# Two-layer graph attention kernel: parameter broadcast on the tensor engine, second-layer weight split moved into the first steps, first pair peeled, and unit order changed around the row transposes

A Trainium2 kernel in raw Bass, reviewed for correctness before it was run.

## The reference

~~~python
import numpy as np
import jax
import jax.numpy as jnp
def _softmax(x, axis=-1):
    return jax.nn.softmax(x, axis=axis)
def _gelu(x):
    return jax.nn.gelu(x, approximate=True)
def _silu(x):
    return jax.nn.silu(x)
def _sigmoid(x):
    return jax.nn.sigmoid(x)
def _layernorm(x, axis=-1, eps=1e-05):
    m = jnp.mean(x, axis=axis, keepdims=True)
    v = jnp.var(x, axis=axis, keepdims=True)
    return (x - m) / jnp.sqrt(v + eps)
def _scatter_add(tgt, idx, src, axis=0):
    return tgt.at[idx].add(src)
def _segment_sum(src, seg, n):
    return jax.ops.segment_sum(src, seg, n)
kernel_name = 'mk_adj_preln_d1_adj_r2_6f2ef9'
def setup_inputs(seed: int=0):
    np.random.seed(seed)
    _w = jnp.asarray
    def _rec_inputs():
        import jax
        import jax.numpy as jnp
        _gk = jax.random.key(seed)
        x = -0.0001538 + 1 * jax.random.normal(jax.random.fold_in(_gk, 1), (16, 512, 384), jnp.float32)
        _a = jax.random.bernoulli(jax.random.fold_in(_gk, 2), 0.015625, (16, 512, 512))
        _af = _a.astype(jnp.float32)
        adj = _af
        return (x, adj)
    x, adj = _rec_inputs()
    def _L0_gnn_setup():
        import jax, jax.numpy as jnp
        import numpy as np
        LN_EPS = 1e-12
        def _digcn_forward(hidden_state, adjacency_matrix, Wl, bl, Ws, bs, Wr, br, ln_w, ln_b):
            B, S, D = hidden_state.shape
            temper = jnp.asarray(D, jnp.float32) ** 0.5
            i = jnp.arange(S)
            upper = (i[None, :] > i[:, None]).astype(hidden_state.dtype)
            lower = (i[None, :] < i[:, None]).astype(hidden_state.dtype)
            def layer(h, params):
                wl, b_l, ws, b_s, wr, b_r, g, beta = params
                u = jnp.einsum('bid,bjd->bij', h, h) / temper
                a = jax.nn.softmax(u, axis=-1)
                delta = a * adjacency_matrix
                attn = delta / (jnp.sum(delta, axis=-1, keepdims=True) + 1e-10)
                hl = h @ wl.T + b_l
                hs = h @ ws.T + b_s
                hr = h @ wr.T + b_r
                diag_a = jnp.diagonal(attn, axis1=1, axis2=2)
                ctx = jnp.einsum('bij,bjd->bid', attn * upper, hl) + diag_a[..., None] * hs + jnp.einsum('bij,bjd->bid', attn * lower, hr)
                mean = ctx.mean(-1, keepdims=True)
                var = ctx.var(-1, keepdims=True)
                o = (ctx - mean) / jnp.sqrt(var + LN_EPS) * g + beta
                return (jax.nn.relu(o), None)
            out, _ = jax.lax.scan(layer, hidden_state, (Wl, bl, Ws, bs, Wr, br, ln_w, ln_b))
            return out
        key = jax.random.key(seed)
        ks = jax.random.split(key, 6)
        B, S, D, L = (8, 512, 384, 2)
        scale = (1.0 / D) ** 0.5
        hidden_state = jax.random.normal(ks[0], (B, S, D), jnp.float32)
        adjacency_matrix = (jax.random.uniform(ks[1], (B, S, S)) < 0.05).astype(jnp.float32)
        Wl = jax.random.normal(ks[2], (L, D, D), jnp.float32) * scale
        Ws = jax.random.normal(ks[3], (L, D, D), jnp.float32) * scale
        Wr = jax.random.normal(ks[4], (L, D, D), jnp.float32) * scale
        bl = jnp.zeros((L, D), jnp.float32)
        bs = jnp.zeros((L, D), jnp.float32)
        br = jnp.zeros((L, D), jnp.float32)
        ln_w = jnp.ones((L, D), jnp.float32)
        ln_b = jnp.zeros((L, D), jnp.float32)
        return dict(hidden_state=hidden_state, adjacency_matrix=adjacency_matrix, Wl=Wl, bl=bl, Ws=Ws, bs=bs, Wr=Wr, br=br, ln_w=ln_w, ln_b=ln_b)
    _L0_gnn_all = _L0_gnn_setup()
    _L0_gnn_in = {k: v for k, v in _L0_gnn_all.items() if k in ('Wl', 'bl', 'Ws', 'bs', 'Wr', 'br', 'ln_w', 'ln_b')}
    del _L0_gnn_all
    return {'x': x, 'adj': adj, 'L0_gnn_Wl': _L0_gnn_in['Wl'], 'L0_gnn_bl': _L0_gnn_in['bl'], 'L0_gnn_Ws': _L0_gnn_in['Ws'], 'L0_gnn_bs': _L0_gnn_in['bs'], 'L0_gnn_Wr': _L0_gnn_in['Wr'], 'L0_gnn_br': _L0_gnn_in['br'], 'L0_gnn_ln_w': _L0_gnn_in['ln_w'], 'L0_gnn_ln_b': _L0_gnn_in['ln_b']}
def reference(x, adj, L0_gnn_Wl, L0_gnn_bl, L0_gnn_Ws, L0_gnn_bs, L0_gnn_Wr, L0_gnn_br, L0_gnn_ln_w, L0_gnn_ln_b):
    import jax
    import jax.numpy as jnp
    def _L0_gnn_ref(hidden_state, adjacency_matrix, Wl, bl, Ws, bs, Wr, br, ln_w, ln_b):
        import jax, jax.numpy as jnp
        import numpy as np
        LN_EPS = 1e-12
        def _digcn_forward(hidden_state, adjacency_matrix, Wl, bl, Ws, bs, Wr, br, ln_w, ln_b):
            B, S, D = hidden_state.shape
            temper = jnp.asarray(D, jnp.float32) ** 0.5
            i = jnp.arange(S)
            upper = (i[None, :] > i[:, None]).astype(hidden_state.dtype)
            lower = (i[None, :] < i[:, None]).astype(hidden_state.dtype)
            def layer(h, params):
                wl, b_l, ws, b_s, wr, b_r, g, beta = params
                u = jnp.einsum('bid,bjd->bij', h, h) / temper
                a = jax.nn.softmax(u, axis=-1)
                delta = a * adjacency_matrix
                attn = delta / (jnp.sum(delta, axis=-1, keepdims=True) + 1e-10)
                hl = h @ wl.T + b_l
                hs = h @ ws.T + b_s
                hr = h @ wr.T + b_r
                diag_a = jnp.diagonal(attn, axis1=1, axis2=2)
                ctx = jnp.einsum('bij,bjd->bid', attn * upper, hl) + diag_a[..., None] * hs + jnp.einsum('bij,bjd->bid', attn * lower, hr)
                mean = ctx.mean(-1, keepdims=True)
                var = ctx.var(-1, keepdims=True)
                o = (ctx - mean) / jnp.sqrt(var + LN_EPS) * g + beta
                return (jax.nn.relu(o), None)
            out, _ = jax.lax.scan(layer, hidden_state, (Wl, bl, Ws, bs, Wr, br, ln_w, ln_b))
            return out
        return _digcn_forward(hidden_state, adjacency_matrix, Wl, bl, Ws, bs, Wr, br, ln_w, ln_b)
    h = jnp.maximum(_layernorm(x, axis=-1), 0.0)
    x = x + _L0_gnn_ref(h, adj, L0_gnn_Wl, L0_gnn_bl, L0_gnn_Ws, L0_gnn_bs, L0_gnn_Wr, L0_gnn_br, L0_gnn_ln_w, L0_gnn_ln_b)
    return x
_drawn_inputs = setup_inputs
def setup_inputs(seed=0):
    import zlib
    import numpy as np
    out = dict(_drawn_inputs(seed))
    spreads = {'L0_gnn_bl': (0.0, 0.1),
     'L0_gnn_bs': (0.0, 0.581),
     'L0_gnn_br': (0.0, 0.1),
     'L0_gnn_ln_w': (1.0, 0.2),
     'L0_gnn_ln_b': (0.0, 0.1)}
    factors = {}
    for name, (base, spread) in spreads.items():
        noise = np.random.default_rng([zlib.crc32(name.encode()), seed]).standard_normal(out[name].shape)
        drawn = base * np.exp(spread * noise) if base else spread * noise
        out[name] = jnp.asarray(drawn.astype(out[name].dtype))
    for name, factor in factors.items():
        out[name] = (out[name] * factor).astype(out[name].dtype)
    return out
~~~

## The kernel before

This version passed the check below.

~~~python
from contextlib import ExitStack
import concourse.bass as bass
from concourse import mybir
F32 = mybir.dt.float32
F32R = mybir.dt.float32r
ALU = mybir.AluOpType
ACT = mybir.ActivationFunctionType
P = 128
def build_digcn(nc, x, adj, wl_t, bl, ws_t, bs, wr_t, br, ln_w, ln_b, out):
    n_graphs, n_rows, dim = x.shape
    layers = wl_t.shape[0]
    pairs = n_graphs // 2
    TILES = n_rows // P
    KB = dim // P
    scale = 1.0 / float(dim) ** 0.5
    STEPS = 2 * layers
    assert (TILES, layers) == (4, 2)
    ORDER = ([("P", t, n) for t in range(TILES) for n in range(3)][:-1]
             + [("E", 0), ("P", TILES - 1, 2), ("E", 1)] + [("T", db) for db in range(KB)]
             + [("C", 0), ("E", 2), ("C", 1), ("E", 3), ("C", 2), ("C", 3)])
    ORDER_LAST = [u for u in ORDER if u[0] != "T"]
    UNITS = len(ORDER)
    ROT = 4
    assert (UNITS * STEPS) % ROT == 0
    CREDIT = 8
    FREED0 = CREDIT + KB
    U_FROM = [0, 1, 2, 2]
    off_at = [0, 3 * P]
    ctx = ExitStack()
    with ctx:
        def sb(name, shape, dt=F32):
            return ctx.enter_context(nc.sbuf_tensor(name, shape, dt))
        def sem(name):
            return ctx.enter_context(nc.semaphore(name))
        ident = sb("ident", [P, P])
        tri = sb("tri", [P, 2, P])
        minus_half = sb("minus_half", [P, TILES])
        w_hi = sb("w_hi", [P, layers, KB, 3 * dim], F32R)
        w_lo = sb("w_lo", [P, layers, KB, 3 * dim], F32R)
        w_stage = sb("w_stage", [P, 3 * dim])
        bias = sb("bias", [P, layers, 3, dim])
        gamma = sb("gamma", [P, layers, dim])
        beta = sb("beta", [P, layers, dim])
        x_sb = [sb(f"x_{g}", [P, TILES, dim]) for g in "ab"]
        adj_sb = [sb(f"adj_{g}", [P, TILES, n_rows]) for g in "ab"]
        x_norm = sb("x_norm", [P, TILES, dim])
        ht_hi = sb("ht_hi", [P, 2, KB, n_rows], F32R)
        ht_lo = sb("ht_lo", [P, 2, KB, n_rows], F32R)
        u_off = sb("u_off", [P, 5 * P])
        e_sb = sb("e_sb", [P, TILES, n_rows])
        proj = sb("proj", [P, 2, 2 * dim])
        hw_hi = sb("hw_hi", [P, TILES, 2 * dim], F32R)
        hw_lo = sb("hw_lo", [P, TILES, 2 * dim], F32R)
        hs = sb("hs", [P, TILES, dim])
        et_hi = sb("et_hi", [P, 2, n_rows], F32R)
        et_lo = sb("et_lo", [P, 2, n_rows], F32R)
        dg = sb("dg", [P, 2, 2, 2, P], F32R)
        z = sb("z", [P, TILES, dim])
        diag_junk = sb("diag_junk", [P, TILES, P])
        neg_max = sb("neg_max", [P, TILES])
        z_sum = sb("z_sum", [P, TILES])
        e_sum = sb("e_sum", [P, TILES])
        e_diag = sb("e_diag", [P, TILES])
        den = sb("den", [P, TILES])
        recip = sb("recip", [P, TILES])
        recip_sq = sb("recip_sq", [P, TILES])
        stats = sb("stats", [P, TILES, 6])
        mv = sb("mv", [P, TILES, 2])
        var_eps = sb("var_eps", [P, TILES])
        rstd = sb("rstd", [P, TILES])
        ln_scale = sb("ln_scale", [P, TILES])
        x_stats = sb("x_stats", [P, TILES, 6])
        x_mv = sb("x_mv", [P, TILES, 2])
        x_var_eps = sb("x_var_eps", [P, TILES])
        x_rstd = sb("x_rstd", [P, TILES])
        x_shift = sb("x_shift", [P, TILES])
        u_ps = [ctx.enter_context(nc.psum_tensor(f"u_ps{t}", [P, n_rows], F32)) for t in range(TILES)]
        rot_ps = [ctx.enter_context(nc.psum_tensor(f"rot_ps{t}", [P, n_rows], F32)) for t in range(ROT)]
        u_raw = sem("u_raw")
        u_full = sem("u_full")
        unit_ready = sem("unit_ready")
        off_copied = sem("off_copied")
        exp_done = sem("exp_done")
        hw_hi_done = sem("hw_hi_done")
        hw_lo_done = sem("hw_lo_done")
        x_shift_done = sem("x_shift_done")
        x_norm_done = sem("x_norm_done")
        ht_hi_done = sem("ht_hi_done")
        et_hi_done = sem("et_hi_done")
        max_done = sem("max_done")
        masked = sem("masked")
        diag_done = sem("diag_done")
        recip_done = sem("recip_done")
        bank_freed = sem("bank_freed")
        stats_done = sem("stats_done")
        aggr_done = sem("aggr_done")
        var_done = sem("var_done")
        final_done = sem("final_done")
        dg_done = sem("dg_done")
        centred = sem("centred")
        scale_done = sem("scale_done")
        affine_done = sem("affine_done")
        rstd_done = sem("rstd_done")
        x_rstd_done = sem("x_rstd_done")
        x_stats_done = sem("x_stats_done")
        x_loaded = [sem(f"x_loaded_{g}") for g in "ab"]
        x_first = [sem(f"x_first_{t}") for t in range(TILES)]
        adj_loaded = [sem(f"adj_loaded_{g}") for g in "ab"]
        out_stored = sem("out_stored")
        consts = sem("consts")
        vec_loaded = sem("vec_loaded")
        w_loaded = [sem("w_loaded_even"), sem("w_loaded_odd")]
        w_hi_done = sem("w_hi_done")
        w_lo0_done = sem("w_lo0_done")
        w_lo1_done = sem("w_lo1_done")
        XS = 2 * TILES + 1
        def bank(s, unit):
            return rot_ps[(UNITS * s + unit) % ROT]
        def value(per_step, it, s, count):
            return it * (STEPS * per_step) + (per_step * s + count)
        def ready(it, s, unit):
            return value(UNITS, it, s, KB + unit + 1)
        def freed(it, s, unit):
            return value(UNITS, it, s, FREED0 + unit + 1)
        def all_pairs(eng, body):
            if pairs > 1:
                with eng.Fori(0, pairs - 1) as it:
                    body(it, False)
            body(pairs - 1, True)
        def rows(dram, graph):
            return dram[graph].rearrange("(t p) n -> p t n", p=P)
        w_parts = [wl_t, wr_t, ws_t]
        chunks = [(layer, kb) for layer in range(layers) for kb in range(KB)]
        z_flat = z[:, :, :].rearrange("p t n -> p (t n)")
        w_stages = [w_stage[:, :], z_flat[:, 0:3 * dim]]
        block = ctx.enter_context(nc.Block())
        @block.sync
        def _(sp):
            def load_w(c):
                layer, kb = chunks[c]
                for n, part in enumerate(w_parts):
                    sp.dma_start(w_stages[c % 2][:, n * dim:(n + 1) * dim],
                                 part[layer, kb * P:(kb + 1) * P, :]).then_inc(w_loaded[c % 2], 16)
            for t in range(TILES):
                sp.dma_start(x_sb[0][:, t, :], rows(x, 0)[:, t, :]).then_inc(x_first[t], 16)
            load_w(0)
            load_w(1)
            sp.dma_start(adj_sb[0][:, :, :], rows(adj, 0)).then_inc(adj_loaded[0], 16)
            for tile, vec in ((bias[:, :, 0, :], bl), (bias[:, :, 1, :], br), (bias[:, :, 2, :], bs),
                              (gamma[:, :, :], ln_w), (beta[:, :, :], ln_b)):
                sp.dma_start(tile, vec.partition_broadcast(P)).then_inc(vec_loaded, 16)
            sp.dma_start(x_sb[1][:, :, :], rows(x, 1)).then_inc(x_loaded[1], 16)
            for c in range(2, len(chunks)):
                if c - 2 < KB:
                    sp.wait_ge(w_lo0_done, c - 1)
                else:
                    sp.wait_ge(w_lo1_done, c - 1 - KB)
                load_w(c)
            sp.dma_start(adj_sb[1][:, :, :], rows(adj, 1)).then_inc(adj_loaded[1], 16)
            def pair(it, last):
                for g in range(2):
                    s = 2 + g
                    if not last:
                        sp.wait_ge(masked, value(TILES, it, s, TILES))
                        sp.dma_start(adj_sb[g][:, :, :], rows(adj, it * 2 + (2 + g))).then_inc(adj_loaded[g], 16)
                    for t in range(TILES):
                        sp.wait_ge(final_done, it * (2 * TILES) + (TILES * g + t + 1))
                        sp.dma_start(rows(out, it * 2 + g)[:, t, :], z[:, t, :]).then_inc(out_stored, 16)
                    if not last:
                        sp.dma_start(x_sb[g][:, :, :], rows(x, it * 2 + (2 + g))).then_inc(x_loaded[g], 16)
            all_pairs(sp, pair)
            sp.wait_ge(out_stored, 16 * (n_graphs * TILES + 1))
        @block.tensor
        def _(pe):
            def products(dst, pairs_of_operands, first=True, last=True):
                n = len(pairs_of_operands)
                for m, (a_hi, a_lo, b_hi, b_lo) in enumerate(pairs_of_operands):
                    pe.matmul(dst, a_hi, b_hi, start=first and m == 0, stop=False)
                    pe.matmul(dst, a_hi, b_lo, start=False, stop=False)
                    done = pe.matmul(dst, a_lo, b_hi, start=False, stop=last and m == n - 1)
                return done
            pe.wait_ge(consts, 6)
            pe.wait_ge(x_norm_done, TILES)
            for db in range(KB):
                for t in range(TILES):
                    done = pe.transpose(rot_ps[(db - KB) % ROT][:, t * P:(t + 1) * P],
                                        x_norm[:, t, db * P:(db + 1) * P], ident[:, :])
                done.then_inc(unit_ready, 1)
            pe.wait_ge(bank_freed, FREED0)
            def step(it, s, last):
                order = ORDER_LAST if last and s == STEPS - 1 else ORDER
                def unit(*what):
                    return order.index(what)
                cur, layer = s % 2, s // 2
                a_t = [ht_hi[:, cur], ht_lo[:, cur]]
                def project(t, n):
                    pe.wait_ge(bank_freed, freed(it, s, unit("P", t, n) - ROT))
                    lo, hi = t * P, (t + 1) * P
                    cols = slice(n * dim, (n + 1) * dim)
                    products(bank(s, unit("P", t, n))[:, 0:dim],
                             [(a_t[0][:, kb, lo:hi], a_t[1][:, kb, lo:hi],
                               w_hi[:, layer, kb, cols], w_lo[:, layer, kb, cols])
                              for kb in range(KB)]).then_inc(unit_ready, 1)
                def transpose_h(db):
                    src = z if s in (1, 2) else x_norm
                    pe.wait_ge(bank_freed, freed(it, s, unit("T", db) - ROT))
                    for t in range(TILES):
                        done = pe.transpose(bank(s, unit("T", db))[:, t * P:(t + 1) * P],
                                            src[:, t, db * P:(db + 1) * P], ident[:, :])
                    done.then_inc(unit_ready, 1)
                def transpose_e(i):
                    pe.wait_ge(masked, value(TILES, it, s, i + 1))
                    pe.wait_ge(bank_freed, freed(it, s, unit("E", i) - ROT))
                    for j in range(TILES):
                        done = pe.transpose(bank(s, unit("E", i))[:, j * P:(j + 1) * P],
                                            e_sb[:, i, j * P:(j + 1) * P], ident[:, :])
                    done.then_inc(unit_ready, 1)
                def attend(i):
                    pe.wait_ge(bank_freed, freed(it, s, max(unit("E", i), unit("C", i) - ROT)))
                    dst = bank(s, unit("C", i))[:, 0:dim]
                    for m, j in enumerate(j for j in range(TILES) if j != i):
                        if i == 0:
                            pe.wait_ge(hw_lo_done, value(TILES, it, s, j + 1))
                        cols = slice((j < i) * dim, ((j < i) + 1) * dim)
                        products(dst, [(et_hi[:, i % 2, j * P:(j + 1) * P], et_lo[:, i % 2, j * P:(j + 1) * P],
                                        hw_hi[:, j, cols], hw_lo[:, j, cols])], first=m == 0, last=False)
                    pe.wait_ge(dg_done, value(2 * TILES, it, s, 2 * (i + 1)))
                    products(dst, [(dg[:, i % 2, 0, n, :], dg[:, i % 2, 1, n, :],
                                    hw_hi[:, i, n * dim:(n + 1) * dim], hw_lo[:, i, n * dim:(n + 1) * dim])
                                   for n in range(2)], first=False).then_inc(unit_ready, 1)
                pe.wait_ge(bank_freed, value(UNITS, it, s, FREED0 + ORDER.index(("T", KB - 1)) + 1 - UNITS))
                for t in range(TILES):
                    lo, hi = t * P, (t + 1) * P
                    left = U_FROM[t] * P
                    products(u_ps[t][:, left:n_rows],
                             [(a_t[0][:, kb, lo:hi], a_t[1][:, kb, lo:hi],
                               a_t[0][:, kb, left:n_rows], a_t[1][:, kb, left:n_rows])
                              for kb in range(KB)]).then_inc(u_raw, 1)
                if s == 0:
                    pe.wait_ge(w_lo0_done, KB)
                if s == 2:
                    pe.wait_ge(w_lo1_done, KB)
                project(0, 0)
                project(0, 1)
                for t in range(1, TILES):
                    if t < TILES - 1:
                        pe.wait_ge(off_copied, value(2, it, s, min(t + 1, 2)))
                    for above in range(U_FROM[t]):
                        at = off_at[above] + (t - above - 1) * P
                        done = pe.transpose(u_ps[t][:, above * P:(above + 1) * P],
                                            u_off[:, at:at + P], ident[:, :])
                    done.then_inc(u_full, 1)
                for what in order[2:]:
                    if what[0] == "P":
                        project(*what[1:])
                    elif what[0] == "T":
                        if what[1] == 0:
                            if s in (1, 2):
                                pe.wait_ge(affine_done, value(TILES, it, s, 0))
                            else:
                                pe.wait_ge(x_norm_done, value(2, it, 0, 8 if s == 0 else 12))
                        transpose_h(what[1])
                    elif what[0] == "E":
                        transpose_e(what[1])
                    else:
                        attend(what[1])
            all_pairs(pe, lambda it, last: [step(it, s, last) for s in range(STEPS)])
        @block.scalar
        def _(act):
            def x_normalise(count, g):
                act.wait_ge(x_shift_done, count)
                for t in range(TILES):
                    act.activation(x_norm[:, t, :], x_sb[g][:, t, :], ACT.Identity, bias=x_shift[:, t:t + 1],
                                   scale=x_rstd[:, t:t + 1]).then_inc(x_norm_done, 1)
            def split_ht(parity, banks):
                for db, (src, count, _) in enumerate(banks):
                    act.wait_ge(unit_ready, count)
                    act.activation(ht_hi[:, parity, db, :], src, ACT.Relu).then_inc(ht_hi_done, 1)
            x_normalise(1, 0)
            split_ht(0, [(rot_ps[(db - KB) % ROT][:, :], db + 1, None) for db in range(KB)])
            for c, (layer, kb) in enumerate(chunks):
                act.wait_ge(w_loaded[c % 2], 48 * (c // 2 + 1))
                act.activation(w_hi[:, layer, kb, :], w_stages[c % 2], ACT.Copy).then_inc(w_hi_done, 1)
            def step(it, s, last):
                order = ORDER_LAST if last and s == STEPS - 1 else ORDER
                def unit(*what):
                    return order.index(what)
                def copy_off(t):
                    act.wait_ge(u_raw, value(TILES, it, s, t + 1))
                    width = (TILES - 1 - t) * P
                    act.activation(u_off[:, off_at[t]:off_at[t] + width], u_ps[t][:, (t + 1) * P:n_rows],
                                   ACT.Copy).then_inc(off_copied, 1)
                def exp(t):
                    act.wait_ge(max_done, value(TILES, it, s, t + 1))
                    act.activation(e_sb[:, t, :], u_ps[t][:, :], ACT.Exp, bias=neg_max[:, t:t + 1],
                                   scale=scale, accum_out=z_sum[:, t:t + 1]).then_inc(exp_done, 1)
                for t in range(2):
                    copy_off(t)
                for t in range(TILES):
                    exp(t)
                def split_proj(t):
                    act.wait_ge(bank_freed, freed(it, s, unit("P", t, 1)))
                    act.activation(hw_hi[:, t, :], proj[:, t % 2, :], ACT.Copy).then_inc(hw_hi_done, 1)
                def split_e(i):
                    act.wait_ge(unit_ready, ready(it, s, unit("E", i)))
                    act.activation(et_hi[:, i % 2, :], bank(s, unit("E", i))[:, :], ACT.Copy).then_inc(et_hi_done, 1)
                for t in range(TILES - 1):
                    split_proj(t)
                if s == 0:
                    x_normalise(it * 2 + 2, 1)
                elif s == STEPS - 1 and not last:
                    x_normalise(it * 2 + 3, 0)
                split_proj(TILES - 1)
                split_e(0)
                split_e(1)
                if order is ORDER:
                    split_ht(1 - s % 2, [(bank(s, unit("T", db))[:, :], ready(it, s, unit("T", db)), None)
                                         for db in range(KB)])
                split_e(2)
                split_e(3)
            all_pairs(act, lambda it, last: [step(it, s, last) for s in range(STEPS)])
        @block.vector
        def _(dve):
            def x_statistics(g, first=False):
                for t in range(TILES):
                    if first:
                        dve.wait_ge(x_first[t], 16)
                    dve.bn_stats(x_stats[:, t, :], x_sb[g][:, t, :]).then_inc(x_stats_done, 1)
            def x_variance(count):
                for t in range(TILES):
                    dve.bn_aggr(x_mv[:, t, :], x_stats[:, t, :]).then_inc(x_stats_done, 1)
                dve.wait_ge(x_stats_done, (count - 1) * XS + 2 * TILES)
                dve.tensor_scalar(x_var_eps[:, :], x_mv[:, :, 1], 1e-5, None, ALU.add).then_inc(x_stats_done, 1)
            def x_shift_of(count):
                dve.wait_ge(x_rstd_done, count)
                dve.scalar_tensor_tensor(out=x_shift[:, :], in0=x_mv[:, :, 0], scalar=-1.0, in1=x_rstd[:, :],
                                         op0=ALU.mult, op1=ALU.mult).then_inc(x_shift_done, 1)
            def low_part(dst, src, hi):
                dve.tensor_tensor(dst, src, hi.bitcast(F32), ALU.subtract).then_inc(bank_freed, 1)
            def split_ht(parity, banks):
                for db, (src, count) in enumerate(banks):
                    dve.wait_ge(ht_hi_done, count)
                    dve.scalar_tensor_tensor(out=ht_lo[:, parity, db, :], in0=src, scalar=0.0,
                                             in1=ht_hi[:, parity, db, :].bitcast(F32), op0=ALU.max,
                                             op1=ALU.subtract).then_inc(bank_freed, 1)
            dve.memset(diag_junk[:, :, :], 0.0).then_inc(bank_freed, CREDIT)
            x_statistics(0, first=True)
            dve.wait_ge(x_stats_done, TILES)
            x_variance(1)
            x_shift_of(1)
            split_ht(0, [(rot_ps[(db - KB) % ROT][:, :], db + 1) for db in range(KB)])
            for c in range(KB):
                dve.wait_ge(w_hi_done, c + 1)
                dve.tensor_tensor(w_lo[:, 0, c, :], w_stages[c % 2], w_hi[:, 0, c, :].bitcast(F32),
                                  ALU.subtract).then_inc(w_lo0_done, 1)
            dve.wait_ge(consts, 6)
            dve.wait_ge(vec_loaded, 5 * 16)
            dve.wait_ge(bank_freed, CREDIT)
            def step(it, s, last):
                order = ORDER_LAST if last and s == STEPS - 1 else ORDER
                def unit(*what):
                    return order.index(what)
                g, layer = s % 2, s // 2
                def row_max(t):
                    if t == 0:
                        dve.wait_ge(off_copied, value(2, it, s, 1))
                    else:
                        dve.wait_ge(u_full, value(3, it, s, t))
                    dve.tensor_scalar(e_sb[:, t, :], u_ps[t][:, :], -scale, None, ALU.mult, ALU.min,
                                      accum_out=neg_max[:, t:t + 1]).then_inc(max_done, 1)
                def mask(t):
                    if t == 0:
                        dve.wait_ge(adj_loaded[g], it * 16 + 16)
                    dve.wait_ge(exp_done, value(TILES, it, s, t + 1))
                    dve.scalar_tensor_tensor(out=e_sb[:, t, :], in0=e_sb[:, t, :], scalar=1.0,
                                             in1=adj_sb[g][:, t, :], op0=ALU.mult, op1=ALU.mult,
                                             accum_out=e_sum[:, t:t + 1]).then_inc(masked, 1)
                def project(t, n):
                    dve.wait_ge(unit_ready, ready(it, s, unit("P", t, n)))
                    if n == 2:
                        dst = hs[:, t, :]
                    else:
                        if n == 0 and t >= 2:
                            dve.wait_ge(hw_lo_done, value(TILES, it, s, t - 1))
                        dst = proj[:, t % 2, n * dim:(n + 1) * dim]
                    dve.tensor_tensor(dst, bank(s, unit("P", t, n))[:, 0:dim], bias[:, layer, n, :],
                                      ALU.add).then_inc(bank_freed, 1)
                def diagonal(t):
                    dve.wait_ge(masked, value(TILES, it, s, t + 1))
                    dve.scalar_tensor_tensor(out=diag_junk[:, t, :], in0=e_sb[:, t, t * P:(t + 1) * P],
                                             scalar=1.0, in1=ident[:, :], op0=ALU.mult, op1=ALU.mult,
                                             accum_out=e_diag[:, t:t + 1]).then_inc(diag_done, 1)
                row_max(0)
                project(0, 0)
                project(0, 1)
                mask(0)
                for t in range(1, TILES):
                    row_max(t)
                project(0, 2)
                mask(1)
                project(1, 0)
                mask(2)
                project(1, 1)
                mask(3)
                project(1, 2)
                dve.wait_ge(masked, value(TILES, it, s, TILES))
                dve.scalar_tensor_tensor(out=den[:, :], in0=z_sum[:, :], scalar=1e-10, in1=e_sum[:, :],
                                         op0=ALU.mult, op1=ALU.add).then_inc(recip_done, 1)
                dve.wait_ge(recip_done, value(3, it, s, 1))
                dve.reciprocal(recip[:, :], den[:, :]).then_inc(recip_done, 1)
                dve.wait_ge(recip_done, value(3, it, s, 2))
                dve.tensor_tensor(recip_sq[:, :], recip[:, :], recip[:, :], ALU.mult).then_inc(recip_done, 1)
                count, x_from = {0: (it * 2 + 2, 1), 3: (it * 2 + 3, 0)}.get(s, (None, None))
                if order is not ORDER:
                    count = None
                if count is not None:
                    dve.wait_ge(x_loaded[x_from], it * 16 + 16)
                    x_statistics(x_from)
                project(2, 0)
                if count is not None:
                    dve.wait_ge(x_stats_done, (count - 1) * XS + TILES)
                project(2, 1)
                if count is not None:
                    x_variance(count)
                project(2, 2)
                if count is not None:
                    x_shift_of(count)
                def split_e(i):
                    dve.wait_ge(et_hi_done, value(TILES, it, s, i + 1))
                    low_part(et_lo[:, i % 2, :], bank(s, unit("E", i))[:, :], et_hi[:, i % 2, :])
                def variance(i):
                    dve.wait_ge(aggr_done, value(TILES, it, s, i + 1))
                    dve.tensor_scalar(var_eps[:, i:i + 1], mv[:, i, 1:2], recip_sq[:, i:i + 1], 1e-12,
                                      ALU.mult, ALU.add).then_inc(var_done, 1)
                def centre(i):
                    if i == 0 and s in (0, 3):
                        dve.wait_ge(out_stored, it * 128 + 16 * (1 + (s == 3) * TILES))
                    dve.scalar_tensor_tensor(out=z[:, i, :], in0=hs[:, i, :], scalar=mv[:, i, 0:1],
                                             in1=gamma[:, layer, :], op0=ALU.subtract,
                                             op1=ALU.mult).then_inc(centred, 1)
                def finish(i):
                    if i == 0:
                        for t in range(TILES):
                            diagonal(t)
                        dve.wait_ge(diag_done, value(TILES, it, s, TILES))
                    else:
                        dve.wait_ge(stats_done, value(TILES, it, s, i))
                    dve.wait_ge(unit_ready, ready(it, s, unit("C", i)))
                    dve.scalar_tensor_tensor(out=hs[:, i, :], in0=hs[:, i, :], scalar=e_diag[:, i:i + 1],
                                             in1=bank(s, unit("C", i))[:, 0:dim], op0=ALU.mult,
                                             op1=ALU.add).then_inc(bank_freed, 1)
                    if i > 0:
                        dve.bn_aggr(mv[:, i - 1, :], stats[:, i - 1, :]).then_inc(aggr_done, 1)
                    dve.wait_ge(bank_freed, freed(it, s, unit("C", i)))
                    dve.bn_stats(stats[:, i, :], hs[:, i, :]).then_inc(stats_done, 1)
                    if 0 < i < TILES - 1:
                        variance(i - 1)
                        centre(i - 1)
                for what in order[order.index(("P", 3, 0)):]:
                    if what[0] == "P":
                        project(*what[1:])
                    elif what == ("T", 0):
                        split_ht(1 - s % 2, [(bank(s, unit("T", db))[:, :], value(KB, it, s, KB + db + 1))
                                             for db in range(KB)])
                    elif what[0] == "E":
                        split_e(what[1])
                    elif what[0] == "C":
                        finish(what[1])
                dve.wait_ge(stats_done, value(TILES, it, s, TILES))
                variance(TILES - 2)
                dve.bn_aggr(mv[:, TILES - 1, :], stats[:, TILES - 1, :]).then_inc(aggr_done, 1)
                variance(TILES - 1)
                centre(TILES - 2)
                centre(TILES - 1)
                dve.wait_ge(rstd_done, value(1, it, s, 1))
                dve.tensor_tensor(ln_scale[:, :], rstd[:, :], recip[:, :], ALU.mult).then_inc(scale_done, 1)
                dve.wait_ge(scale_done, value(1, it, s, 1))
                for t in range(TILES):
                    dve.wait_ge(centred, value(TILES, it, s, t + 1))
                    dve.scalar_tensor_tensor(out=z[:, t, :], in0=z[:, t, :], scalar=ln_scale[:, t:t + 1],
                                             in1=beta[:, layer, :], op0=ALU.mult,
                                             op1=ALU.add).then_inc(affine_done, 1)
                if layer == 1:
                    for t in range(TILES):
                        dve.wait_ge(affine_done, value(TILES, it, s, t + 1))
                        dve.scalar_tensor_tensor(out=z[:, t, :], in0=z[:, t, :], scalar=0.0,
                                                 in1=x_sb[g][:, t, :], op0=ALU.max,
                                                 op1=ALU.add).then_inc(final_done, 1)
            all_pairs(dve, lambda it, last: [step(it, s, last) for s in range(STEPS)])
        @block.gpsimd
        def _(pool):
            pool.memset(ident[:, :], 0.0).then_inc(consts, 1)
            pool.memset(tri[:, :, :], 1.0).then_inc(consts, 1)
            pool.memset(minus_half[:, :], -0.5).then_inc(consts, 1)
            pool.wait_ge(consts, 3)
            pool.affine_select(out=ident[:, :], in_=ident[:, :], compare_op=ALU.not_equal, fill=1.0,
                               base=0, pattern=[[-1, P]], channel_multiplier=1).then_inc(consts, 1)
            pool.affine_select(out=tri[:, 0, :], in_=tri[:, 0, :], compare_op=ALU.is_gt, fill=0.0,
                               base=0, pattern=[[-1, P]], channel_multiplier=1).then_inc(consts, 1)
            pool.affine_select(out=tri[:, 1, :], in_=tri[:, 1, :], compare_op=ALU.is_gt, fill=0.0,
                               base=0, pattern=[[1, P]], channel_multiplier=-1).then_inc(consts, 1)
            pool.memset(rstd[:, :], 0.0).then_inc(out_stored, 16)
            def x_rstd_of(count):
                pool.wait_ge(x_stats_done, count * XS)
                pool.tensor_tensor(x_rstd[:, :], x_var_eps[:, :], minus_half[:, :], ALU.pow).then_inc(x_rstd_done, 1)
            x_rstd_of(1)
            for c in range(KB, 2 * KB):
                pool.wait_ge(w_hi_done, c + 1)
                pool.tensor_tensor(w_lo[:, 1, c - KB, :], w_stages[c % 2],
                                   w_hi[:, 1, c - KB, :].bitcast(F32), ALU.subtract).then_inc(w_lo1_done, 1)
            pool.wait_ge(vec_loaded, 5 * 16)
            def step(it, s, last):
                order = ORDER_LAST if last and s == STEPS - 1 else ORDER
                def unit(*what):
                    return order.index(what)
                for t in range(TILES):
                    if t == 2 and s == 0:
                        x_rstd_of(it * 2 + 2)
                    elif t == 2 and s == 3 and not last:
                        x_rstd_of(it * 2 + 3)
                    pool.wait_ge(hw_hi_done, value(TILES, it, s, t + 1))
                    pool.tensor_tensor(hw_lo[:, t, :], proj[:, t % 2, :], hw_hi[:, t, :].bitcast(F32),
                                       ALU.subtract).then_inc(hw_lo_done, 1)
                for i in range(TILES):
                    for part, src in enumerate((et_hi, et_lo)):
                        if part == 0:
                            pool.wait_ge(et_hi_done, value(TILES, it, s, i + 1))
                        else:
                            pool.wait_ge(bank_freed, freed(it, s, unit("E", i)))
                        block_t = src[:, i % 2, i * P:(i + 1) * P].bitcast(F32)
                        pool.tensor_tensor(dg[:, i % 2, part, :, :], block_t.unsqueeze(1).to_broadcast([P, 2, P]),
                                           tri[:, :, :], ALU.mult).then_inc(dg_done, 1)
                pool.wait_ge(var_done, value(TILES, it, s, TILES))
                pool.tensor_tensor(rstd[:, :], var_eps[:, :], minus_half[:, :], ALU.pow).then_inc(rstd_done, 1)
            all_pairs(pool, lambda it, last: [step(it, s, last) for s in range(STEPS)])
def kernel(x, adj, L0_gnn_Wl, L0_gnn_bl, L0_gnn_Ws, L0_gnn_bs, L0_gnn_Wr, L0_gnn_br, L0_gnn_ln_w, L0_gnn_ln_b):
    import numpy as np
    import concourse.bacc as bacc
    from concourse.bass_utils import run_bass_kernel_spmd
    nc = bacc.Bacc("TRN2", target_bir_lowering=False, num_devices=1)
    data = {
        "x": x, "adj": adj,
        "wl_t": np.transpose(L0_gnn_Wl, (0, 2, 1)), "bl": L0_gnn_bl,
        "ws_t": np.transpose(L0_gnn_Ws, (0, 2, 1)), "bs": L0_gnn_bs,
        "wr_t": np.transpose(L0_gnn_Wr, (0, 2, 1)), "br": L0_gnn_br,
        "ln_w": L0_gnn_ln_w, "ln_b": L0_gnn_ln_b,
    }
    arrays, args = {}, {}
    for name, value in data.items():
        a = np.ascontiguousarray(value)
        arrays[f"{name}_dram"] = a
        args[name] = nc.dram_tensor(f"{name}_dram", a.shape, mybir.dt.from_np(a.dtype), kind="ExternalInput").ap()
    args["out"] = nc.dram_tensor("out_dram", x.shape, F32, kind="ExternalOutput").ap()
    build_digcn(nc, **args)
    result = run_bass_kernel_spmd(nc, [arrays], core_ids=[0])
    return result.results[0]["out_dram"]
~~~

## The change

The change shortens the prologue and smooths the steady state. The five parameter vectors are loaded as single rows into buffers that are still idle, and are spread over 128 partitions by a ones-row matmul into the `u_ps` banks. Only layer 0's weights are split before the first step; layer 1's are rounded and split inside the first pair, which is peeled from the loop for that purpose. The second row transpose moves ahead of the last projection, the scalar and GpSimd engines follow that order, and the residual add is interleaved with the affine step so that stores start earlier.

~~~diff
--- before.py
+++ after.py
@@ -9,15 +9,16 @@
 def build_digcn(nc, x, adj, wl_t, bl, ws_t, bs, wr_t, br, ln_w, ln_b, out):
     n_graphs, n_rows, dim = x.shape
     layers = wl_t.shape[0]
     pairs = n_graphs // 2
+    assert pairs > 2
     TILES = n_rows // P
     KB = dim // P
     scale = 1.0 / float(dim) ** 0.5
     STEPS = 2 * layers
     assert (TILES, layers) == (4, 2)
     ORDER = ([("P", t, n) for t in range(TILES) for n in range(3)][:-1]
-             + [("E", 0), ("P", TILES - 1, 2), ("E", 1)] + [("T", db) for db in range(KB)]
+             + [("E", 0), ("E", 1), ("P", TILES - 1, 2)] + [("T", db) for db in range(KB)]
              + [("C", 0), ("E", 2), ("C", 1), ("E", 3), ("C", 2), ("C", 3)])
     ORDER_LAST = [u for u in ORDER if u[0] != "T"]
     UNITS = len(ORDER)
     ROT = 4
@@ -33,12 +34,13 @@
         def sem(name):
             return ctx.enter_context(nc.semaphore(name))
         ident = sb("ident", [P, P])
         tri = sb("tri", [P, 2, P])
+        ones = sb("ones", [1, P])
         minus_half = sb("minus_half", [P, TILES])
         w_hi = sb("w_hi", [P, layers, KB, 3 * dim], F32R)
         w_lo = sb("w_lo", [P, layers, KB, 3 * dim], F32R)
-        w_stage = sb("w_stage", [P, 3 * dim])
+        w_stage = sb("w_stage", [P, 2, 3 * dim])
         bias = sb("bias", [P, layers, 3, dim])
         gamma = sb("gamma", [P, layers, dim])
         beta = sb("beta", [P, layers, dim])
         x_sb = [sb(f"x_{g}", [P, TILES, dim]) for g in "ab"]
@@ -108,9 +110,11 @@
         adj_loaded = [sem(f"adj_loaded_{g}") for g in "ab"]
         out_stored = sem("out_stored")
         consts = sem("consts")
         vec_loaded = sem("vec_loaded")
-        w_loaded = [sem("w_loaded_even"), sem("w_loaded_odd")]
+        w_loaded = [sem(f"w_loaded_{c}") for c in range(layers * KB)]
+        vec_spread = sem("vec_spread")
+        vec_copied = sem("vec_copied")
         w_hi_done = sem("w_hi_done")
         w_lo0_done = sem("w_lo0_done")
         w_lo1_done = sem("w_lo1_done")
         XS = 2 * TILES + 1
@@ -122,43 +126,47 @@
             return value(UNITS, it, s, KB + unit + 1)
         def freed(it, s, unit):
             return value(UNITS, it, s, FREED0 + unit + 1)
         def all_pairs(eng, body):
-            if pairs > 1:
-                with eng.Fori(0, pairs - 1) as it:
-                    body(it, False)
-            body(pairs - 1, True)
+            body(0, True, False)
+            with eng.Fori(1, pairs - 1) as it:
+                body(it, False, False)
+            body(pairs - 1, False, True)
         def rows(dram, graph):
             return dram[graph].rearrange("(t p) n -> p t n", p=P)
         w_parts = [wl_t, wr_t, ws_t]
         chunks = [(layer, kb) for layer in range(layers) for kb in range(KB)]
-        z_flat = z[:, :, :].rearrange("p t n -> p (t n)")
-        w_stages = [w_stage[:, :], z_flat[:, 0:3 * dim]]
+        def flat(tile, lo, hi):
+            return tile[:, :, :].rearrange("p t n -> p (t n)")[:, lo:hi]
+        w_stages = [w_stage[:, 0, :], w_stage[:, 1, :], flat(z, 0, 3 * dim),
+                    w_stage[:, 0, :], w_stage[:, 1, :], w_stage[:, 0, :]]
+        n_vec = layers * dim
+        vectors = [(bl, e_sb, 0, bias, 0), (br, e_sb, n_vec, bias, 1), (bs, x_norm, 0, bias, 2),
+                   (ln_w, x_norm, n_vec, gamma, None), (ln_b, hs, 0, beta, None)]
         block = ctx.enter_context(nc.Block())
         @block.sync
         def _(sp):
             def load_w(c):
                 layer, kb = chunks[c]
                 for n, part in enumerate(w_parts):
-                    sp.dma_start(w_stages[c % 2][:, n * dim:(n + 1) * dim],
-                                 part[layer, kb * P:(kb + 1) * P, :]).then_inc(w_loaded[c % 2], 16)
+                    sp.dma_start(w_stages[c][:, n * dim:(n + 1) * dim],
+                                 part[layer, kb * P:(kb + 1) * P, :]).then_inc(w_loaded[c], 16)
+            for vec, stage, at, _, _ in vectors:
+                sp.dma_start(flat(stage, at, at + n_vec)[0:1, :],
+                             vec.rearrange("(a l) n -> a (l n)", a=1)).then_inc(vec_loaded, 16)
             for t in range(TILES):
                 sp.dma_start(x_sb[0][:, t, :], rows(x, 0)[:, t, :]).then_inc(x_first[t], 16)
-            load_w(0)
-            load_w(1)
+            for c in range(KB):
+                load_w(c)
             sp.dma_start(adj_sb[0][:, :, :], rows(adj, 0)).then_inc(adj_loaded[0], 16)
-            for tile, vec in ((bias[:, :, 0, :], bl), (bias[:, :, 1, :], br), (bias[:, :, 2, :], bs),
-                              (gamma[:, :, :], ln_w), (beta[:, :, :], ln_b)):
-                sp.dma_start(tile, vec.partition_broadcast(P)).then_inc(vec_loaded, 16)
             sp.dma_start(x_sb[1][:, :, :], rows(x, 1)).then_inc(x_loaded[1], 16)
-            for c in range(2, len(chunks)):
-                if c - 2 < KB:
-                    sp.wait_ge(w_lo0_done, c - 1)
-                else:
-                    sp.wait_ge(w_lo1_done, c - 1 - KB)
-                load_w(c)
+            sp.wait_ge(w_lo0_done, 2)
+            load_w(KB)
+            load_w(KB + 1)
             sp.dma_start(adj_sb[1][:, :, :], rows(adj, 1)).then_inc(adj_loaded[1], 16)
-            def pair(it, last):
+            sp.wait_ge(w_lo1_done, 1)
+            load_w(KB + 2)
+            def pair(it, first, last):
                 for g in range(2):
                     s = 2 + g
                     if not last:
                         sp.wait_ge(masked, value(TILES, it, s, TILES))
@@ -178,17 +186,26 @@
                     pe.matmul(dst, a_hi, b_hi, start=first and m == 0, stop=False)
                     pe.matmul(dst, a_hi, b_lo, start=False, stop=False)
                     done = pe.matmul(dst, a_lo, b_hi, start=False, stop=last and m == n - 1)
                 return done
-            pe.wait_ge(consts, 6)
+            pe.wait_ge(consts, 7)
+            pe.wait_ge(vec_loaded, 16 * len(vectors))
+            for n in range(layers * len(vectors)):
+                _, stage, at, _, _ = vectors[n // layers]
+                at += n % layers * dim
+                if n >= TILES:
+                    pe.wait_ge(vec_copied, n - TILES + 1)
+                pe.matmul(u_ps[n % TILES][:, 0:dim], ones[0:1, :], flat(stage, at, at + dim)[0:1, :],
+                          start=True, stop=True).then_inc(vec_spread, 1)
             pe.wait_ge(x_norm_done, TILES)
             for db in range(KB):
                 for t in range(TILES):
                     done = pe.transpose(rot_ps[(db - KB) % ROT][:, t * P:(t + 1) * P],
                                         x_norm[:, t, db * P:(db + 1) * P], ident[:, :])
                 done.then_inc(unit_ready, 1)
             pe.wait_ge(bank_freed, FREED0)
-            def step(it, s, last):
+            pe.wait_ge(vec_copied, layers * len(vectors))
+            def step(it, s, first, last):
                 order = ORDER_LAST if last and s == STEPS - 1 else ORDER
                 def unit(*what):
                     return order.index(what)
                 cur, layer = s % 2, s // 2
@@ -235,11 +252,11 @@
                     products(u_ps[t][:, left:n_rows],
                              [(a_t[0][:, kb, lo:hi], a_t[1][:, kb, lo:hi],
                                a_t[0][:, kb, left:n_rows], a_t[1][:, kb, left:n_rows])
                               for kb in range(KB)]).then_inc(u_raw, 1)
-                if s == 0:
+                if first and s == 0:
                     pe.wait_ge(w_lo0_done, KB)
-                if s == 2:
+                if first and s == 2:
                     pe.wait_ge(w_lo1_done, KB)
                 project(0, 0)
                 project(0, 1)
                 for t in range(1, TILES):
@@ -263,26 +280,34 @@
                     elif what[0] == "E":
                         transpose_e(what[1])
                     else:
                         attend(what[1])
-            all_pairs(pe, lambda it, last: [step(it, s, last) for s in range(STEPS)])
+            all_pairs(pe, lambda it, first, last: [step(it, s, first, last) for s in range(STEPS)])
         @block.scalar
         def _(act):
             def x_normalise(count, g):
                 act.wait_ge(x_shift_done, count)
                 for t in range(TILES):
                     act.activation(x_norm[:, t, :], x_sb[g][:, t, :], ACT.Identity, bias=x_shift[:, t:t + 1],
                                    scale=x_rstd[:, t:t + 1]).then_inc(x_norm_done, 1)
             def split_ht(parity, banks):
-                for db, (src, count, _) in enumerate(banks):
+                for db, (src, count) in enumerate(banks):
                     act.wait_ge(unit_ready, count)
                     act.activation(ht_hi[:, parity, db, :], src, ACT.Relu).then_inc(ht_hi_done, 1)
+            def round_w(c):
+                layer, kb = chunks[c]
+                act.wait_ge(w_loaded[c], 16 * len(w_parts))
+                act.activation(w_hi[:, layer, kb, :], w_stages[c], ACT.Copy).then_inc(w_hi_done, 1)
+            for n in range(layers * len(vectors)):
+                _, _, _, tile, part = vectors[n // layers]
+                dst = tile[:, n % layers, :] if part is None else tile[:, n % layers, part, :]
+                act.wait_ge(vec_spread, n + 1)
+                act.activation(dst, u_ps[n % TILES][:, 0:dim], ACT.Copy).then_inc(vec_copied, 1)
             x_normalise(1, 0)
-            split_ht(0, [(rot_ps[(db - KB) % ROT][:, :], db + 1, None) for db in range(KB)])
-            for c, (layer, kb) in enumerate(chunks):
-                act.wait_ge(w_loaded[c % 2], 48 * (c // 2 + 1))
-                act.activation(w_hi[:, layer, kb, :], w_stages[c % 2], ACT.Copy).then_inc(w_hi_done, 1)
-            def step(it, s, last):
+            split_ht(0, [(rot_ps[(db - KB) % ROT][:, :], db + 1) for db in range(KB)])
+            for c in range(KB):
+                round_w(c)
+            def step(it, s, first, last):
                 order = ORDER_LAST if last and s == STEPS - 1 else ORDER
                 def unit(*what):
                     return order.index(what)
                 def copy_off(t):
@@ -309,17 +334,22 @@
                 if s == 0:
                     x_normalise(it * 2 + 2, 1)
                 elif s == STEPS - 1 and not last:
                     x_normalise(it * 2 + 3, 0)
+                split_e(0)
                 split_proj(TILES - 1)
-                split_e(0)
                 split_e(1)
                 if order is ORDER:
-                    split_ht(1 - s % 2, [(bank(s, unit("T", db))[:, :], ready(it, s, unit("T", db)), None)
+                    split_ht(1 - s % 2, [(bank(s, unit("T", db))[:, :], ready(it, s, unit("T", db)))
                                          for db in range(KB)])
                 split_e(2)
                 split_e(3)
-            all_pairs(act, lambda it, last: [step(it, s, last) for s in range(STEPS)])
+                if first and s == 0:
+                    round_w(KB)
+                    round_w(KB + 1)
+                if first and s == 1:
+                    round_w(KB + 2)
+            all_pairs(act, lambda it, first, last: [step(it, s, first, last) for s in range(STEPS)])
         @block.vector
         def _(dve):
             def x_statistics(g, first=False):
                 for t in range(TILES):
@@ -350,14 +380,14 @@
             x_shift_of(1)
             split_ht(0, [(rot_ps[(db - KB) % ROT][:, :], db + 1) for db in range(KB)])
             for c in range(KB):
                 dve.wait_ge(w_hi_done, c + 1)
-                dve.tensor_tensor(w_lo[:, 0, c, :], w_stages[c % 2], w_hi[:, 0, c, :].bitcast(F32),
+                dve.tensor_tensor(w_lo[:, 0, c, :], w_stages[c], w_hi[:, 0, c, :].bitcast(F32),
                                   ALU.subtract).then_inc(w_lo0_done, 1)
-            dve.wait_ge(consts, 6)
-            dve.wait_ge(vec_loaded, 5 * 16)
+            dve.wait_ge(consts, 7)
+            dve.wait_ge(vec_copied, layers * len(vectors))
             dve.wait_ge(bank_freed, CREDIT)
-            def step(it, s, last):
+            def step(it, s, first, last):
                 order = ORDER_LAST if last and s == STEPS - 1 else ORDER
                 def unit(*what):
                     return order.index(what)
                 g, layer = s % 2, s // 2
@@ -474,26 +504,32 @@
                 centre(TILES - 1)
                 dve.wait_ge(rstd_done, value(1, it, s, 1))
                 dve.tensor_tensor(ln_scale[:, :], rstd[:, :], recip[:, :], ALU.mult).then_inc(scale_done, 1)
                 dve.wait_ge(scale_done, value(1, it, s, 1))
-                for t in range(TILES):
+                def affine(t):
                     dve.wait_ge(centred, value(TILES, it, s, t + 1))
                     dve.scalar_tensor_tensor(out=z[:, t, :], in0=z[:, t, :], scalar=ln_scale[:, t:t + 1],
                                              in1=beta[:, layer, :], op0=ALU.mult,
                                              op1=ALU.add).then_inc(affine_done, 1)
+                def add_x(t):
+                    dve.wait_ge(affine_done, value(TILES, it, s, t + 1))
+                    dve.scalar_tensor_tensor(out=z[:, t, :], in0=z[:, t, :], scalar=0.0,
+                                             in1=x_sb[g][:, t, :], op0=ALU.max,
+                                             op1=ALU.add).then_inc(final_done, 1)
+                for t in range(TILES):
+                    affine(t)
+                    if layer == 1 and t > 0:
+                        add_x(t - 1)
                 if layer == 1:
-                    for t in range(TILES):
-                        dve.wait_ge(affine_done, value(TILES, it, s, t + 1))
-                        dve.scalar_tensor_tensor(out=z[:, t, :], in0=z[:, t, :], scalar=0.0,
-                                                 in1=x_sb[g][:, t, :], op0=ALU.max,
-                                                 op1=ALU.add).then_inc(final_done, 1)
-            all_pairs(dve, lambda it, last: [step(it, s, last) for s in range(STEPS)])
+                    add_x(TILES - 1)
+            all_pairs(dve, lambda it, first, last: [step(it, s, first, last) for s in range(STEPS)])
         @block.gpsimd
         def _(pool):
             pool.memset(ident[:, :], 0.0).then_inc(consts, 1)
             pool.memset(tri[:, :, :], 1.0).then_inc(consts, 1)
             pool.memset(minus_half[:, :], -0.5).then_inc(consts, 1)
-            pool.wait_ge(consts, 3)
+            pool.memset(ones[:, :], 1.0).then_inc(consts, 1)
+            pool.wait_ge(consts, 4)
             pool.affine_select(out=ident[:, :], in_=ident[:, :], compare_op=ALU.not_equal, fill=1.0,
                                base=0, pattern=[[-1, P]], channel_multiplier=1).then_inc(consts, 1)
             pool.affine_select(out=tri[:, 0, :], in_=tri[:, 0, :], compare_op=ALU.is_gt, fill=0.0,
                                base=0, pattern=[[-1, P]], channel_multiplier=1).then_inc(consts, 1)
@@ -503,37 +539,48 @@
             def x_rstd_of(count):
                 pool.wait_ge(x_stats_done, count * XS)
                 pool.tensor_tensor(x_rstd[:, :], x_var_eps[:, :], minus_half[:, :], ALU.pow).then_inc(x_rstd_done, 1)
             x_rstd_of(1)
-            for c in range(KB, 2 * KB):
+            def split_w(c):
                 pool.wait_ge(w_hi_done, c + 1)
-                pool.tensor_tensor(w_lo[:, 1, c - KB, :], w_stages[c % 2],
-                                   w_hi[:, 1, c - KB, :].bitcast(F32), ALU.subtract).then_inc(w_lo1_done, 1)
-            pool.wait_ge(vec_loaded, 5 * 16)
-            def step(it, s, last):
+                pool.tensor_tensor(w_lo[:, 1, c - KB, :], w_stages[c], w_hi[:, 1, c - KB, :].bitcast(F32),
+                                   ALU.subtract).then_inc(w_lo1_done, 1)
+            def step(it, s, first, last):
                 order = ORDER_LAST if last and s == STEPS - 1 else ORDER
                 def unit(*what):
                     return order.index(what)
-                for t in range(TILES):
-                    if t == 2 and s == 0:
-                        x_rstd_of(it * 2 + 2)
-                    elif t == 2 and s == 3 and not last:
-                        x_rstd_of(it * 2 + 3)
+                def split_proj(t):
                     pool.wait_ge(hw_hi_done, value(TILES, it, s, t + 1))
                     pool.tensor_tensor(hw_lo[:, t, :], proj[:, t % 2, :], hw_hi[:, t, :].bitcast(F32),
                                        ALU.subtract).then_inc(hw_lo_done, 1)
-                for i in range(TILES):
+                def mask_diagonal(i):
                     for part, src in enumerate((et_hi, et_lo)):
                         if part == 0:
                             pool.wait_ge(et_hi_done, value(TILES, it, s, i + 1))
                         else:
                             pool.wait_ge(bank_freed, freed(it, s, unit("E", i)))
                         block_t = src[:, i % 2, i * P:(i + 1) * P].bitcast(F32)
                         pool.tensor_tensor(dg[:, i % 2, part, :, :], block_t.unsqueeze(1).to_broadcast([P, 2, P]),
                                            tri[:, :, :], ALU.mult).then_inc(dg_done, 1)
+                split_proj(0)
+                split_proj(1)
+                if s == 0:
+                    x_rstd_of(it * 2 + 2)
+                elif s == STEPS - 1 and not last:
+                    x_rstd_of(it * 2 + 3)
+                split_proj(2)
+                mask_diagonal(0)
+                split_proj(3)
+                for i in range(1, TILES):
+                    mask_diagonal(i)
+                if first and s == 0:
+                    split_w(KB)
+                    split_w(KB + 1)
+                if first and s == 1:
+                    split_w(KB + 2)
                 pool.wait_ge(var_done, value(TILES, it, s, TILES))
                 pool.tensor_tensor(rstd[:, :], var_eps[:, :], minus_half[:, :], ALU.pow).then_inc(rstd_done, 1)
-            all_pairs(pool, lambda it, last: [step(it, s, last) for s in range(STEPS)])
+            all_pairs(pool, lambda it, first, last: [step(it, s, first, last) for s in range(STEPS)])
 def kernel(x, adj, L0_gnn_Wl, L0_gnn_bl, L0_gnn_Ws, L0_gnn_bs, L0_gnn_Wr, L0_gnn_br, L0_gnn_ln_w, L0_gnn_ln_b):
     import numpy as np
     import concourse.bacc as bacc
     from concourse.bass_utils import run_bass_kernel_spmd
~~~

## The check

The check is the build for the chip, then a run in the instruction-level simulator with its race detector on. The run must end, and the outputs must be finite and agree with the reference within bounds. The ways it can end:

A. it passes
B. a data race: two accesses to the same memory (SBUF, PSUM or DRAM) that nothing orders, a PSUM bank conflict among them
C. a semaphore race: a wait that different increments can meet, or an increment or clear that is not ordered with a wait and can change what the wait sees
D. deadlock or hang: instructions wait on each other for ever, whether the build finds the cycle, the simulator stops, or the run times out
E. NaN or inf turns up in an output or on the way
F. wrong values: finite, but they differ from the reference by more than the check allows
G. a read of memory that was never written or still holds another tile's data, or an access out of bounds
H. the build refuses the kernel: no space, an operand or instruction that the hardware rules do not allow, or a check of the builder such as low-precision accumulation
I. the chip stops the program with an error

## The review, before the run

**Unit order and PSUM rotation (highest risk).**
- The new indices are P(3,1)=10, E0=11, E1=12, P(3,2)=13, T=14..16, C0=17, E2=18, C1=19, E3=20, C2=21, C3=22. There are still 23 units per step, and 92 per pair is divisible by 4.
- PE and DVE both walk `order`, so `unit_ready` and `bank_freed` rise in the same sequence.
- Every PE unit waits for `unit - ROT` or later. P(3,2) waits for 9, T1 for E0, T2 for E1, and C0 for max(11,13)=13.
- In `ORDER_LAST`, C0=14 waits for 11, C1=16 for 12, C2=18 for 15 and C3=19 for 17. Each covers both the bank and `et_lo`.
- T2 stays at 16, so the wait at the start of each step is unchanged.

**Deadlock from the new engine order.**
- ACT runs `split_e(0)` and then `split_proj(3)`. The first needs PE's E0, which needs unit 7 freed; the second needs unit 10 freed by DVE.
- GpSimd runs `mask_diagonal(0)` before `split_proj(3)`. It needs DVE's E0, whose predecessor P(3,0) waits only for `hw_lo_done` count 2, already given by `split_proj(0)` and `split_proj(1)`.
- `attend(0)` needs `hw_lo_done` count 4, which follows. No cycle was found.

**`dg`, `et_hi`, `et_lo` reuse.** E0 of a step comes after the previous step's `attend(2)` in PE order, and E2 comes after C0. E0 and E1 use different slots.

**Parameter staging.**
- PE waits for `vec_loaded` 80, the full count of five DMAs, and for `consts` 7 (four memsets plus three selects).
- Matmul n reuses bank n % 4 only after `vec_copied` reaches n − 3. PE waits for all ten copies before step 0 writes `u_ps`.
- `x_norm` is overwritten by ACT only after ACT has seen `vec_spread` 10. `e_sb` and `hs` are overwritten by DVE only after `vec_copied` 10, which also covers DVE's reads of `bias`, `gamma` and `beta`.
- Offsets 0 and 768, each 768 long, fit `e_sb` (2048), `x_norm` (1536) and `hs` (1536). Only partition 0 is read. The output is 384 fp32 columns, inside one bank as the Trainium skill's "PSUM — Partial Sum Buffer" page requires.

**Weight stages.**
- Chunks 0, 1 and 2 use stage 0, stage 1 and `z`. Loads 3 and 4 wait for `w_lo0_done` 2, and load 5 waits for `w_lo1_done` 1. Each `w_loaded[c]` is awaited at 48, its three DMAs.
- `w_hi_done` rises in chunk order, matching `c + 1`. PE takes `w_lo1_done` 3 at the first step 2, and program order covers later trips.
- SP blocks on `w_lo1_done` 1 after the `x_sb[1]` and `adj_sb[1]` loads are issued. Step 0 needs nothing further from SP, because `centre(0)` there needs only the credit of 16.
- `z` as a stage is read by ACT before DVE's first `centre`, through `w_hi_done` 3.

**Loop peel.** Trips are 0, 1..6 and 7. Counts use absolute `it`, and graph loads reach 2·6+3=15. The final store count is 16·65, as before.

**Affine and residual.** `add_x(t)` waits for `affine_done` t+1, and DVE issues these in order. The x reload follows all four `final_done` counts, so every read of `x_sb[g]` has finished.

**GpSimd constants.** Dropping its `vec_loaded` wait removes no needed order: `tri` is reached through `et_hi_done`, which descends from PE's `consts` 7 wait. `minus_half` is covered by `consts` 4.

**SBUF space (least trust).** The listed tensors sum to about 209,900 bytes per partition, after adding 4,608 for the stage and 512 for `ones`. The skill's "SBUF — State Buffer" page gives 224 − 16 KiB, or 212,992 bytes. The margin is about 3 KB, and padding the eighteen small tensors to 128 bytes would take roughly 1.8 KB of it.

**Numerics.** A one-term fp32 product with 1.0 reproduces the vector. The residual expression is unchanged.

Chances: A 0.88, B 0.04, C 0.01, D 0.02, E 0.005, F 0.01, G 0.01, H 0.02, I 0.005.
Forecast: A

## The result

The version passed the check.

## Why

One run is shown for this version and it passed. The version before also passed. No run with a wait left out is shown, so every slip named below is not run and rests on reading the code.

**Parameter spread through `u_ps`.** Ten matmuls share four banks. From n = 4 on, PE waits with `pe.wait_ge(vec_copied, n - TILES + 1)`, so n = 4 writes bank 0 only after ACT's first copy has left it. One less in that count would let PE overwrite a bank that ACT may still be reading.

**Staging buffers used again.** `x_norm` holds `bs` and `ln_w` until matmul n = 7. ACT finishes its copy loop, whose last wait is `vec_spread` 10, before `x_normalise(1, 0)` writes `x_norm`. With that call ahead of the loop, nothing would order the overwrite after those matmuls. For `e_sb` and `hs`, DVE waits on `dve.wait_ge(vec_copied, layers * len(vectors))`, which is 10. The same wait covers its reads of `bias`, `gamma` and `beta`.

**Weight stages.** Chunks 3 and 4 go into stages 0 and 1 after `sp.wait_ge(w_lo0_done, 2)`. At that point DVE has finished chunks 0 and 1, and its `w_hi_done` waits cover ACT's reads. A wait of 1 would leave chunk 4's load unordered against the reads of chunk 1. Chunk 5 follows `sp.wait_ge(w_lo1_done, 1)`, so chunk 3 has left stage 0. Each `w_loaded[c]` counts three DMAs and is awaited at 48, their full sum.

**Layer 1 split inside the first pair.** `rstd` on GpSimd now stands behind `split_w(KB)` and `split_w(KB + 1)`.
- These wait for ACT's `round_w`, which stands after `split_e(3)`.
- `split_e(3)` needs E3, which PE issues after `attend(1)`, and `attend(1)` needs `dg_done` 4.
- GpSimd gives `dg_done` 4 in `mask_diagonal(1)`, earlier in its own code.
- The loads behind these two `round_w` calls need only `w_lo0_done` 2 from DVE's prologue; chunk 5's load, rounded and split in step 1, needs `w_lo1_done` 1, which `split_w(KB)` gives in step 0.

So the chain has no cycle. PE meets `pe.wait_ge(w_lo1_done, KB)` at step 2 of trip 0. Later trips need no wait because the split weights are never rewritten.

**New unit order.** PE and DVE both follow `order`, so `unit_ready` and `bank_freed` count the same units. In GpSimd's code `split_proj(1)` comes before `mask_diagonal(0)`. In DVE's code `project(3, 0)`, which waits for `hw_lo_done` 2, comes before `split_e(0)`. With `mask_diagonal(0)` ahead of `split_proj(1)`, GpSimd would wait for DVE's E0 while DVE waited for GpSimd's second split, and neither could move.

**Bank rotation.** There are still 23 units per step and 92 per pair, a multiple of 4, so `bank(s, unit)` stays valid without `it`.

**Space.** The tensors sum to about 209,900 bytes per partition. The build accepted them.

The evidence does not settle which waits are needed. Several are also implied by other chains: PE's wait for all ten copies, for example, comes after `x_norm_done`, which ACT raises behind those copies. The size of the numerical margin is not shown.

## On a chip

A simulator pass leaves open how the kernel behaves under real timing, with many engines raising semaphores at completion. The Trainium skill's page "VectorE: DVE Perf Modes" warns of a trn2 deadlock from high-rate semaphore increments and advises spacing them; nothing shown tells whether this kernel comes near that rate.

## The review in hindsight

The forecast was right. The deciding step was to recount the unit indices after the swap (E0 at 11, E1 at 12, P(3,2) at 13, and separately for `ORDER_LAST`) and then to check each engine's new order against the waits. In particular it found that "P(3,0) waits only for `hw_lo_done` count 2, already given by `split_proj(0)` and `split_proj(1)`". That is a point on which `mask_diagonal(0)` before `split_proj(3)` depends.

One gap is real. For the weight split in the first pair, the review checked counts, stage reuse and that SP's wait does not hold up step 0. It did not trace the new chain in which GpSimd's `rstd` stands behind `split_w`, which stands behind ACT's `round_w`, which stands behind `split_e(3)`. The chain has no cycle because `mask_diagonal(1)` comes earlier in GpSimd's code, but the review left that unsaid.

It gave SBUF space the least trust. Its sum agrees with a recount of the listed shapes, and the build accepted the kernel.

## What to carry to other kernels

When idle buffers or PSUM banks are borrowed for a prologue, find for each one the first later writer and the wait that places it after the last borrowed read. When one engine's work order changes, list the waits of each engine in code order and check that no count waited for is given by an instruction that stands, directly or through other engines, behind something the waiting engine does later. When setup work moves into a peeled first trip, trace what now stands behind it on the same engine, and check that each semaphore fed by several DMAs is awaited at the full sum of the DMAs that can have raised it by then.
